# Two-layer gated recurrence and linear attention with routed expert feed-forward

A Trainium2 kernel in raw Bass, and a series of changes to it. Each change is traced through the code, then its result is given.

Each engine runs its own instruction queue, and counting semaphores are the only order between queues. After the first layer, which sorts rows by expert group, the second layer goes through steps k in which a front stage prepares sequence k while twenty expert units, u = 0 to 19, finish sequence j = k - 1. For each unit the tensor queue multiplies into one of three ring banks (`m_gu`), the scalar queue applies Silu (`m_sg`), the vector queue forms `h1` (`m_h`), the tensor queue turns it into bank 2 (`m_hT`), a copy fills `h1T` (`m_hTs`), and the down product accumulates in bank 3 (`m_y`). The scalar queue makes that copy, except for units 14 and 15, which the vector queue takes. Front stages sit at fixed u and pass normalised rows, projections and expert logits through banks 4 to 6.

## The inputs

The reference program's inputs, by name, type and shape:

~~~text
L0_attn_x: float32 [8, 512, 128]
L0_attn_Wg: float32 [128, 128]
L0_attn_bg: float32 [128]
L0_attn_Wv: float32 [128, 128]
L0_attn_bv: float32 [128]
L0_attn_Wd: float32 [128, 128]
L0_attn_bd: float32 [128]
L0_ffn_macro_w: float32 [128, 4]
L0_ffn_micro_w: float32 [4, 128, 2]
L0_ffn_gate_w: float32 [8, 128, 256]
L0_ffn_up_w: float32 [8, 128, 256]
L0_ffn_down_w: float32 [8, 256, 128]
L1_attn_Wq: float32 [128, 128]
L1_attn_bq: float32 [128]
L1_attn_Wk: float32 [128, 128]
L1_attn_bk: float32 [128]
L1_attn_Wv: float32 [128, 128]
L1_attn_bv: float32 [128]
L1_attn_Wo: float32 [128, 128]
L1_attn_bo: float32 [128]
L1_ffn_gate_w: float32 [8, 128]
L1_ffn_w1: float32 [8, 128, 128]
L1_ffn_w2: float32 [8, 128, 128]
L1_ffn_w3: float32 [8, 128, 128]
L1_ffn_w1s: float32 [1, 128, 128]
L1_ffn_w2s: float32 [1, 128, 128]
L1_ffn_w3s: float32 [1, 128, 128]
~~~

## The kernel

This version passes the check below. Parts that the changes do not touch are left out, as marked.

~~~python
from contextlib import ExitStack
import concourse.bass as bass
from concourse import mybir
ALU = mybir.AluOpType
ACT = mybir.ActivationFunctionType
AX_X = mybir.AxisListType.X
F32 = mybir.dt.float32
I32 = mybir.dt.int32
U32 = mybir.dt.uint32
P = 128
SEQS = 8
TPS = 4
SEQ = TPS * P
TILES = SEQS * TPS
HALVES = 2
HT = TILES // HALVES
HSEQ = SEQS // HALVES
GROUPS = 4
EPG = 2
F0 = 256
FT = HT + GROUPS - 1
SORTED = HALVES * FT
ROW = P + EPG
HC = EPG * F0 // P
E1 = 8
PAIRS = E1 // 2
UNITS = PAIRS + 1
USEQ = UNITS * TPS
GU0 = EPG * F0
W0 = 2 * GU0 + HC * P
NR = GROUPS + GROUPS * EPG
RING = 3
BANKS = (0, 1, 7)
SCORE_BANKS = (6, 4, 5, 6)
EXP_AT = 15
DVE_TURNS = (14, 15)
LN_EPS = 1e-5
TOPK_EPS = 1e-9
ATT_EPS = 1e-6
MAGIC = float(1 << 23)
C_ID, C_LOWER, C_CAUSAL, C_ONES = (i * P for i in range(4))
C_FALL = C_CAUSAL + SEQ
C_TILE = C_FALL + E1
CONSTS = C_TILE + FT
def gated_recurrent_moe_two_layers(
    nc, x, consts, router0, attn0_w, attn0_b, experts0,
    attn1_w, attn1_b, wo1, bo1, w13, w2, out,
):
    ctx = ExitStack()
    with ctx:
        def sb(name, shape, dt=F32):
            return ctx.enter_context(nc.sbuf_tensor(name, shape, dt))
        def sem(name):
            return ctx.enter_context(nc.semaphore(name))
        sorted_rows = nc.dram_tensor("sorted_rows", [SORTED * P, ROW], F32, kind="Internal").ap()
        sorted_y = nc.dram_tensor("sorted_y", [SORTED * P, P], F32, kind="Internal").ap()
        x_t = x.rearrange("b (t p) d -> b p t d", p=P)
        out_t = out.rearrange("b (t p) d -> (b t) p d", p=P)
        rows_t = sorted_rows.rearrange("(n p) c -> p n c", p=P)
        y_t = sorted_y.rearrange("(n p) c -> p n c", p=P)
        ps = ctx.enter_context(nc.psum_tensor("ps", [P, 8, 512], F32))
        cst = sb("cst", [P, CONSTS])
        ident = cst[:, C_ID:C_ID + P]
        lower = cst[:, C_LOWER:C_LOWER + P]
        ones = cst[:, C_ONES:C_ONES + P]
        fall = cst[:, C_FALL:C_FALL + E1]
        r0 = sb("r0", [P, NR])
        a0w = sb("a0w", [P, 3 * P])
        a0b = sb("a0b", [P, 3])
        a0bh = sb("a0bh", [P, 3])
        w0s = sb("w0s", [P, GROUPS * W0])
# ... lines 72 to 153 left out
        h1 = sb("h1", [P, RING, 2 * P])
        h1T = sb("h1T", [P, 2, 2 * P])
        gf = sb("gf", [P, 2, P])
        of = sb("of", [P, 2, P])
        xo = sb("xo", [P, 2, P])
        names = """dummy_set warm x_in consts_in attn0_in attn1_in experts0_in experts1_in zeroed zero_tile pool_const
# ... lines 160 to 162 left out
            f_row f_turned f_w f_xT f_gate f_up f_sg f_h f_hT f_hTs f_down f_y gathered
            c_chain c_gy c_var c_rstd c_xn c_turned c_xT c_copy c_q c_k c_lin c_expq c_qkT
            c_v c_lg c_lgm c_exp c_scores c_a c_at c_num c_den c_s1
            m_gu m_sg m_h m_hT m_hTs m_y m_gf m_of m_xo""".split()
        s = {n: sem(n) for n in names}
        sorted_in = [sem(f"sorted_in{h}") for h in range(HALVES)]
        y_stored = [sem(f"y_stored{h}") for h in range(HALVES)]
        o_stored = [sem(f"o_stored{i}") for i in range(2)]
        def wait(eng, name, value):
            if not (isinstance(value, int) and value <= 0):
                eng.wait_ge(s[name] if isinstance(name, str) else name, value)
        FREE = 16
        scattered = [sem(f"scattered{h}") for h in range(HALVES)]
        def tile_of(tiles, n):
            return tiles[bass.ds(n, 1)].rearrange("o p c -> (o p) c")
        def seq_of(tiles, q):
            return tiles[:, bass.ds(q * TPS, TPS), :]
        def tile_at(tiles, n):
            return tiles[:, bass.ds(n, 1), :].rearrange("p o c -> p (o c)")
        def before_in_ring(j, u):
            if u >= RING:
                return USEQ * j + u - RING + 1
            if isinstance(j, int) and j == 0:
                return 0
            return USEQ * (j - 1) + max(v for v in range(USEQ) if v % RING == u) + 1
        block = ctx.enter_context(nc.Block())
        @block.sync
# ... lines 190 to 225 left out
        def _(pool):
# ... lines 227 to 245 left out
            def gather(b):
                if b % HSEQ == 0:
                    pool.wait_ge(y_stored[b // HSEQ], 16)
                if b > 0:
                    pool.wait_ge(s["gathered"], 16 * TPS * b)
                for t in range(TPS * b, TPS * (b + 1)):
                    pool.indirect_dma_start(
                        ya[:, t, :], None, sorted_y[0:FT * P * (b // HSEQ + 1)],
                        bass.IndirectOffsetOnAxis(ap=slot[:, t:t + 1], axis=0)).then_inc(s["gathered"], 16)
            def row_at_hand(n, par):
                wait(pool, "f_turned", n - 1)
                wait(pool, "f_w", n - 1)
                pool.tensor_copy(srow[:, par, :], tile_at(sorted_sb, n)).then_inc(s["f_row"], 1)
            def rows_at_hand(i):
                for par in range(2):
                    row_at_hand(2 * i + par, par)
# ... lines 262 to 274 left out
            for b in range(SEQS):
# ... lines 276 to 280 left out
                for t in range(TPS):
                    if b > 0:
                        pool.wait_ge(s["m_gu"], USEQ * (b - 1) + UNITS * (t + 1))
                    pool.tensor_copy(xc[:, t, :], xn1T[:, t * P:(t + 1) * P]).then_inc(s["c_copy"], 1)
        @block.scalar
        def _(act):
            act.wait_ge(s["dummy_set"], 1)
            nc.scalar.activation(dummy[:, 1:2], dummy[:, 0:1], ACT.Silu).then_inc(s["warm"], 1)
            def xnT_out(h, j):
                act.wait_ge(s["turned"], HSEQ * h + j + 1)
                q = HSEQ * h + j
                nc.scalar.copy(xnT[:, q * SEQ:(q + 1) * SEQ], ps[:, j, :]).then_inc(s["xnT_ready"], 1)
            def lgT_out(h, j):
                act.wait_ge(s["routed"], HSEQ * h + j + 1)
                if HSEQ * h + j >= 2:
                    act.wait_ge(s["lg_turned"], HSEQ * h + j - 1)
                nc.scalar.copy(lgT[:, j % 2, :], ps[0:NR, 4 + j % 2, :]).then_inc(s["lgT_ready"], 1)
# ... lines 298 to 313 left out
            def rec_tanh(q, par):
                act.wait_ge(s["rec_mm"], q + 1)
                wait(act, "rec_scan", q - 1)
                nc.scalar.activation(tg[:, par, :], ps[:, 3 * par, :], ACT.Tanh, bias=a0bh[:, 0:1], scale=0.5)
                nc.scalar.activation(tv[:, par, :], ps[:, 3 * par + 1, :], ACT.Tanh, bias=a0b[:, 1:2])
                nc.scalar.activation(td[:, par, :], ps[:, 3 * par + 2, :], ACT.Tanh, bias=a0bh[:, 2:3],
                                     scale=0.5).then_inc(s["rec_act"], 1)
            def rec_out(q, par):
                act.wait_ge(s["rec_turned"], q + 1)
                nc.scalar.copy(seq_of(sT, q), ps[:, 6 + par, :].rearrange("p (t d) -> p t d", d=P)).then_inc(s["rec_out"], 1)
            def rec_pair(i):
                rec_tanh(2 * i, 0)
                if not (isinstance(i, int) and i == 0):
                    rec_out(2 * i - 1, 1)
                rec_tanh(2 * i + 1, 1)
                rec_out(2 * i, 0)
            rec_pair(0)
            with act.Fori(1, SEQS // 2) as i:
                rec_pair(i)
            rec_out(SEQS - 1, 1)
            def sxT_out(n, par):
                act.wait_ge(s["f_turned"], n + 1)
                nc.scalar.copy(sxT[:, par, :], ps[:, 7, 0:P]).then_inc(s["f_xT"], 1)
            def gate_silu(n, par):
                act.wait_ge(s["f_gate"], n + 1)
                wait(act, "f_h", n - 1)
                nc.scalar.activation(sg0[:, par, :], ps[:, par, :], ACT.Silu).then_inc(s["f_sg"], 1)
            def h0T_out(n, par):
                act.wait_ge(s["f_hT"], n + 1)
                nc.scalar.copy(h0T[:, par, :], ps[:, 4 + par, :]).then_inc(s["f_hTs"], 1)
            def experts0_slot(n, par, before=1, after=1):
                gate_silu(n, par)
                if after:
                    sxT_out(n + 1, 1 - par)
                if before:
                    h0T_out(n - 1, 1 - par)
            sxT_out(0, 0)
            experts0_slot(0, 0, before=0)
            experts0_slot(1, 1)
            with act.Fori(1, SORTED // 2 - 1) as i:
                experts0_slot(2 * i, 0)
                experts0_slot(2 * i + 1, 1)
            experts0_slot(SORTED - 2, 0)
            experts0_slot(SORTED - 1, 1, after=0)
            h0T_out(SORTED - 1, 1)
            def front(k, u):
                if u == 0:
                    act.wait_ge(s["gathered"], 16 * TPS * (k + 1))
                    nc.scalar.activation(gy[:, :].rearrange("p (t d) -> p t d", d=P), seq_of(ya, k),
                                         ACT.Silu).then_inc(s["c_gy"], 1)
                if u == 8:
                    act.wait_ge(s["c_turned"], k + 1)
                    wait(act, "c_copy", TPS * k)
                    nc.scalar.copy(xn1T[:, :], ps[:, 4, :]).then_inc(s["c_xT"], 1)
                for at_u, i, name in ((10, 0, "c_q"), (11, 1, "c_k")):
                    if u == at_u:
                        act.wait_ge(s[name], k + 1)
                        nc.scalar.activation(linq[:, i, :], ps[:, 5 + i, :], ACT.Identity,
                                             bias=a1b1[:, i:i + 1]).then_inc(s["c_lin"], 1)
                if u == EXP_AT:
                    act.wait_ge(s["c_lin"], 2 * (k + 1))
                    for i in range(2):
                        nc.scalar.activation(expq[:, i, :], linq[:, i, :], ACT.Exp,
                                             bias=minus_one[:, 0:1]).then_inc(s["c_expq"], 1)
                    act.wait_ge(s["c_lgm"], k + 1)
                    nc.scalar.activation(e1[:, :, :], lg[:, :, :], ACT.Exp).then_inc(s["c_exp"], 1)
            def unit_silu(j, u):
                t, p = divmod(u, UNITS)
                n = USEQ * j + u
                if u == 0:
                    act.wait_ge(s["c_scores"], j + 1)
                act.wait_ge(s["m_gu"], n + 1)
                wait(act, "m_h", before_in_ring(j, u))
                bank = ps[:, BANKS[u % RING], :]
                if p < PAIRS:
                    for e in range(2):
                        last = nc.scalar.activation(sg1[:, u % RING, e * P:(e + 1) * P], bank[:, e * P:(e + 1) * P],
                                                    ACT.Silu, scale=score[:, t, 2 * p + e:2 * p + e + 1])
                else:
                    last = nc.scalar.activation(sg1[:, u % RING, 0:P], bank[:, 0:P], ACT.Silu)
                last.then_inc(s["m_sg"], 1)
            def unit_hT(j, u):
                n = USEQ * j + u
                w = 2 * P if u % UNITS < PAIRS else P
                act.wait_ge(s["m_hT"], n + 1)
                if u - 1 in DVE_TURNS:
                    act.wait_ge(s["m_hTs"], n)
                nc.scalar.copy(h1T[:, u % 2, 0:w], ps[:, 2, 0:w]).then_inc(s["m_hTs"], 1)
            def final_silu(j, t):
                act.wait_ge(s["m_y"], USEQ * j + UNITS * (t + 1))
                if t >= 2:
                    act.wait_ge(s["m_of"], TPS * j + t - 1)
                else:
                    wait(act, "m_of", TPS * j + t - 1)
                nc.scalar.activation(gf[:, t % 2, :], ps[:, 3, 0:P], ACT.Silu).then_inc(s["m_gf"], 1)
            def step(k, fronts=True, tiles=True, before=True):
                for u in range(USEQ):
                    if tiles:
                        unit_silu(k - 1, u)
                        if (before or u >= 2) and u - 2 not in DVE_TURNS:
                            unit_hT(k - 1, u - 2)
                        if (u - 2) % UNITS == 0 and (before or u > 2):
                            final_silu(k - 1, (u - 2) // UNITS - 1)
                    if fronts:
                        front(k, u)
            act.wait_ge(s["bias1_ready"], 1)
            act.wait_ge(s["pool_const"], 3)
            step(0, tiles=False)
            step(1, before=False)
            with act.Fori(2, SEQS) as k:
                step(k)
            step(SEQS, fronts=False)
            unit_hT(SEQS - 1, USEQ - 2)
            unit_hT(SEQS - 1, USEQ - 1)
            final_silu(SEQS - 1, TPS - 1)
        @block.tensor
        def _(pe):
            pe.wait_ge(s["consts_in"], 32)
            def turn_xn(h, j):
                pe.wait_ge(s["normed"], HSEQ * h + j + 1)
                for t in range(TPS):
                    last = pe.transpose(ps[:, j, t * P:(t + 1) * P], xnb[:, TPS * j + t, :], ident)
                last.then_inc(s["turned"], 1)
            def route(h, j):
                q = HSEQ * h + j
                pe.wait_ge(s["xnT_ready"], q + 1)
                if q >= 2:
                    pe.wait_ge(s["lgT_ready"], q - 1)
                pe.matmul(ps[0:NR, 4 + j % 2, :], r0[:, :], xnT[:, q * SEQ:(q + 1) * SEQ],
                          start=True, stop=True).then_inc(s["routed"], 1)
            def turn_logits(h, j):
                pe.wait_ge(s["lgT_ready"], HSEQ * h + j + 1)
                if h > 0 and j == 0:
                    pe.wait_ge(s["scored"], h)
                for t in range(TPS):
                    c = (TPS * j + t) * NR
                    last = pe.transpose(ps[:, 6, c:c + NR], lgT[:, j % 2, t * P:(t + 1) * P], ident[0:NR, 0:NR])
                last.then_inc(s["lg_turned"], 1)
# ... lines 452 to 468 left out
            def rec_project(q, par):
                wait(pe, "rec_act", q - 1)
                for i in range(3):
                    last = pe.matmul(ps[:, 3 * par + i, :], a0w[:, i * P:(i + 1) * P],
                                     xnT[:, bass.ds(q * SEQ, SEQ)], start=True, stop=True)
                last.then_inc(s["rec_mm"], 1)
            def rec_turn(q, par):
                pe.wait_ge(s["rec_scan"], q + 1)
                for t in range(TPS):
                    last = pe.transpose(ps[:, 6 + par, t * P:(t + 1) * P], scan[:, par, t * P:(t + 1) * P], ident)
                last.then_inc(s["rec_turned"], 1)
            def rec_pair(i):
                rec_project(2 * i, 0)
                if not (isinstance(i, int) and i == 0):
                    rec_turn(2 * i - 1, 1)
                rec_project(2 * i + 1, 1)
                rec_turn(2 * i, 0)
# ... lines 486 to 498 left out
            def group_of(reg):
                return pe.snap(reg, min_val=0, max_val=(GROUPS - 1) * W0)
            def turn_rows(n, par):
                pe.wait_ge(s["f_row"], n + 1)
                pe.transpose(ps[:, 7, 0:P], srow[:, par, 0:P], ident).then_inc(s["f_turned"], 1)
            def gate(n, par):
                g = group_of(at_hand[par])
                pe.wait_ge(s["f_xT"], n + 1)
                pe.matmul(ps[:, par, :], sxT[:, par, :], w0s[:, bass.ds(g, GU0)],
                          start=True, stop=True).then_inc(s["f_gate"], 1)
            def up(n, par):
                g = group_of(at_hand[par])
                pe.matmul(ps[:, 2 + par, :], sxT[:, par, :], w0s[:, bass.ds(g + GU0, GU0)],
                          start=True, stop=True).then_inc(s["f_up"], 1)
            def turn_h0(n, par):
                pe.wait_ge(s["f_h"], n + 1)
                for c in range(HC):
                    last = pe.transpose(ps[:, 4 + par, c * P:(c + 1) * P], h0[:, par, c * P:(c + 1) * P], ident)
                last.then_inc(s["f_hT"], 1)
            def down(n, par):
                g = group_of(behind[par])
                pe.wait_ge(s["f_hTs"], n + 1)
                wait(pe, "f_y", n)
                for c in range(HC):
                    last = pe.matmul(ps[:, 6, 0:P], h0T[:, par, c * P:(c + 1) * P],
                                     w0s[:, bass.ds(g + 2 * GU0 + c * P, P)], start=(c == 0), stop=(c == HC - 1))
                last.then_inc(s["f_down"], 1)
            def experts0_slot(n, par, before=2, after=1):
                gate(n, par)
                if before > 1:
                    down(n - 2, par)
                pe.reg_mov(behind[par], at_hand[par])
                if after:
                    turn_rows(n + 1, 1 - par)
                up(n, par)
                if after:
                    pe.reg_load(at_hand[1 - par], group[0:1, bass.ds(n + 1, 1)])
                if before > 0:
                    turn_h0(n - 1, 1 - par)
            pe.reg_load(at_hand[0], group[0:1, 0:1])
            turn_rows(0, 0)
            pe.wait_ge(s["fused_out"], 1)
            experts0_slot(0, 0, before=0)
            experts0_slot(1, 1, before=1)
            with pe.Fori(1, SORTED // 2 - 1) as i:
                experts0_slot(2 * i, 0)
                experts0_slot(2 * i + 1, 1)
            experts0_slot(SORTED - 2, 0)
            experts0_slot(SORTED - 1, 1, after=0)
            down(SORTED - 2, 0)
            turn_h0(SORTED - 1, 1)
            down(SORTED - 1, 1)
            pe.wait_ge(s["experts1_in"], 16 * 3)
            pe.wait_ge(s["f_y"], SORTED)
            def front(k, u):
                if u == 8:
                    pe.wait_ge(s["c_xn"], k + 1)
                    for t in range(TPS):
                        last = pe.transpose(ps[:, 4, t * P:(t + 1) * P], xn1[:, t, :], ident)
                    last.then_inc(s["c_turned"], 1)
                if u == 10:
                    pe.wait_ge(s["c_xT"], k + 1)
                    wait(pe, "c_s1", k)
                    pe.matmul(ps[:, 5, :], a1w[:, 0:P], xn1T[:, :], start=True, stop=True).then_inc(s["c_q"], 1)
                if u == 11:
                    pe.matmul(ps[:, 6, :], a1w[:, P:2 * P], xn1T[:, :], start=True, stop=True).then_inc(s["c_k"], 1)
                for at_u, bank, pair in ((12, 4, 0), (13, 5, 1)):
                    if u == at_u:
                        if pair:
                            pe.wait_ge(s["c_lin"], 2 * k + 1)
                        for t in (2 * pair, 2 * pair + 1):
                            o = (t % 2) * (P + E1)
                            last = pe.matmul(ps[:, bank, o:o + P + E1], xn1T[:, t * P:(t + 1) * P], vg_w[:, :],
                                             start=True, stop=True)
                        last.then_inc(s["c_v"], 1)
            def scores(k, sr):
                if sr == 0:
                    pe.wait_ge(s["c_qkT"], 2 * (k + 1))
                    pe.wait_ge(s["c_lg"], 2 * (k + 1))
                if sr == 3:
                    pe.wait_ge(s["c_at"], TPS * k + 1)
                pe.matmul(ps[:, SCORE_BANKS[sr], 0:SEQ - sr * P], kT[:, sr * P:(sr + 1) * P], qT[:, sr * P:SEQ],
                          start=True, stop=True).then_inc(s["c_a"], 1)
            def attend(j):
                pe.wait_ge(s["c_at"], TPS * (j + 1))
                for c in range(TPS):
                    o = (c % 2) * (P + 1)
                    for sr in range(c + 1):
                        last = pe.matmul(ps[:, 5 + c // 2, o:o + P + 1], at[:, sr, c * P:(c + 1) * P], vo[:, sr, :],
                                         start=(sr == 0), stop=(sr == c))
                last.then_inc(s["c_num"], 1)
            def unit_gu(j, u):
                t, p = divmod(u, UNITS)
                w = 4 * P if p < PAIRS else 2 * P
                if p == 0:
                    pe.wait_ge(s["c_copy"], TPS * j + t + 1)
                wait(pe, "m_h", before_in_ring(j, u))
                pe.matmul(ps[:, BANKS[u % RING], 0:w], xc[:, t, :], w13s[:, 4 * P * p:4 * P * p + w],
                          start=True, stop=True).then_inc(s["m_gu"], 1)
            def unit_turn(j, u):
                n = USEQ * j + u
                pe.wait_ge(s["m_h"], n + 1)
                wait(pe, "m_hTs", n)
                for e in range(2 if u % UNITS < PAIRS else 1):
                    last = pe.transpose(ps[:, 2, e * P:(e + 1) * P], h1[:, u % USEQ % RING, e * P:(e + 1) * P], ident)
                last.then_inc(s["m_hT"], 1)
            def unit_down(j, u):
                t, p = divmod(u, UNITS)
                n = USEQ * j + u
                pe.wait_ge(s["m_hTs"], n + 1)
                if p == 0:
                    pe.wait_ge(s["m_gf"], FREE + TPS * j + t)
                for e in range(2 if p < PAIRS else 1):
                    last = pe.matmul(ps[:, 3, 0:P], h1T[:, u % 2, e * P:(e + 1) * P],
                                     w2s[:, (2 * p + e) * P:(2 * p + e + 1) * P],
                                     start=(p == 0 and e == 0), stop=(p == PAIRS))
                last.then_inc(s["m_y"], 1)
            def step(k, fronts=True, tiles=True, before=True):
                for u in range(USEQ):
                    if tiles:
                        unit_gu(k - 1, u)
                        if before or u >= 2:
                            unit_turn(k - 1, u - 2)
                        if 1 <= u <= TPS:
                            scores(k - 1, u - 1)
                        if before or u >= 3:
                            unit_down(k - 1, u - 3)
                        if u == TPS + 2:
                            attend(k - 1)
                    if fronts:
                        front(k, u)
            step(0, tiles=False)
            step(1, before=False)
            with pe.Fori(2, SEQS) as k:
                step(k)
            step(SEQS, fronts=False)
            unit_turn(SEQS - 1, USEQ - 2)
            unit_down(SEQS - 1, USEQ - 3)
            unit_turn(SEQS - 1, USEQ - 1)
            unit_down(SEQS - 1, USEQ - 2)
            unit_down(SEQS - 1, USEQ - 1)
        @block.vector
        def _(dve):
            chain = [0]
            def link(ins):
                chain[0] += 1
                ins.then_inc(s["chain"], 1)
                dve.wait_ge(s["chain"], chain[0])
# ... lines 647 to 650 left out
            def stats(h):
                dve.wait_ge(s["x_in"], 16 * HSEQ * (h + 1))
                for i in range(2):
                    r = range(2 * TPS * i, 2 * TPS * (i + 1))
                    for t in r:
                        last = nc.vector.bn_stats(st[:, t, :], xa[:, HT * h + t, :])
                    link(last)
                    for t in r:
                        last = nc.vector.bn_aggr(mv[:, t, :], st[:, t, :])
                    link(last)
                    nc.vector.tensor_scalar(var[:, r.start:r.stop], mv[:, r.start:r.stop, 1], LN_EPS, None,
                                            ALU.add).then_inc(s["vars"], 1)
            def normalise(h):
                if h > 0:
                    dve.wait_ge(s["turned"], HSEQ * h)
                    dve.wait_ge(s["rows_ready"], HSEQ * h)
                for j in range(HSEQ):
                    if j % 2 == 0:
                        dve.wait_ge(s["rstds"], 2 * h + j // 2 + 1)
                    for t in range(TPS * j, TPS * (j + 1)):
                        last = nc.vector.tensor_scalar(xnb[:, t, :], xa[:, HT * h + t, :], mv[:, t, 0:1], rstd[:, t:t + 1],
                                                       ALU.subtract, ALU.mult)
                    last.then_inc(s["normed"], 1)
# ... lines 674 to 736 left out
            def rec_scan(q, par):
                dve.wait_ge(s["rec_act"], q + 1)
                nc.vector.tensor_scalar(td[:, par, :], td[:, par, :], 0.499, 0.5, ALU.mult, ALU.add).then_inc(s["rec_x"], 1)
                nc.vector.scalar_tensor_tensor(tg[:, par, :], tg[:, par, :], 1.0, tv[:, par, :],
                                               ALU.add, ALU.mult).then_inc(s["rec_x"], 1)
                dve.wait_ge(s["rec_x"], 2 * q + 2)
                wait(dve, "rec_turned", q - 1)
                nc.vector.tensor_tensor_scan(scan[:, par, :], td[:, par, :], tg[:, par, :], 0.0,
                                             ALU.mult, ALU.add).then_inc(s["rec_scan"], 1)
            def rec_pair(i):
                rec_scan(2 * i, 0)
                rec_scan(2 * i + 1, 1)
# ... lines 749 to 752 left out
            nc.vector.tensor_copy(vg_w[:, 0:P], ps[:, 6, 0:P])
            nc.vector.tensor_copy(bv_wo[:, :], ps[:, 6, P:2 * P]).then_inc(s["fused_out"], 1)
            def weights(n, par):
                dve.wait_ge(s["f_row"], n + 1)
                wait(dve, "f_h", n - 1)
                nc.vector.tensor_copy(sw[:, par, :], srow[:, par, P:ROW]).then_inc(s["f_w"], 1)
            def hidden(n, par):
                dve.wait_ge(s["f_sg"], n + 1)
                wait(dve, "f_hT", n - 1)
                dve.wait_ge(s["f_w"], n + 1)
                dve.wait_ge(s["f_up"], n + 1)
                for e in range(EPG):
                    c = slice(e * F0, (e + 1) * F0)
                    last = nc.vector.scalar_tensor_tensor(h0[:, par, c], sg0[:, par, c], sw[:, par, e:e + 1],
                                                          ps[:, 2 + par, c], ALU.mult, ALU.mult)
                last.then_inc(s["f_h"], 1)
            def result(n):
                dve.wait_ge(s["f_down"], n + 1)
                nc.vector.tensor_copy(tile_at(sorted_sb, n)[:, 0:P], ps[:, 6, 0:P]).then_inc(s["f_y"], 1)
            def experts0_slot(n, par, before=2, after=1):
                if after:
                    weights(n + 1, 1 - par)
                if before > 1:
                    result(n - 2)
                hidden(n, par)
            weights(0, 0)
            experts0_slot(0, 0, before=0)
            experts0_slot(1, 1, before=1)
            with dve.Fori(1, SORTED // 2 - 1) as i:
                experts0_slot(2 * i, 0)
                experts0_slot(2 * i + 1, 1)
            experts0_slot(SORTED - 2, 0)
            experts0_slot(SORTED - 1, 1, after=0)
            result(SORTED - 2)
            result(SORTED - 1)
            R_AT = (1, 1, 1, 1, 0, 0, 0, 0, 0, 0, 0, 0, 0, 0, 1, 0, 0, 4, 4, 8)
            R_STEPS = sum(R_AT)
            def front(k, u):
                n = [R_STEPS * k + sum(R_AT[:u])]
                def then(ins):
                    n[0] = n[0] + 1
                    ins.then_inc(s["c_chain"], 1)
                    dve.wait_ge(s["c_chain"], n[0])
                by_expert = [P, TPS, E1]
                g3 = gy[:, :].rearrange("p (t d) -> p t d", d=P)
                if u == 0:
                    dve.wait_ge(s["c_gy"], k + 1)
                    then(nc.vector.tensor_tensor(g3, g3, seq_of(sT, k), ALU.mult))
                if u == 1:
                    then(nc.vector.scalar_tensor_tensor(seq_of(xa, k), g3, 0.5, seq_of(xa, k), ALU.mult, ALU.add))
                if u == 2:
                    for t in range(TPS):
                        last = nc.vector.bn_stats(st1[:, t, :], xa[:, bass.ds(k * TPS + t, 1), :].rearrange("p o d -> p (o d)"))
                    then(last)
                if u == 3:
                    for t in range(TPS):
                        last = nc.vector.bn_aggr(mv1[:, t, :], st1[:, t, :])
                    then(last)
                    nc.vector.tensor_scalar(var1[:, :], mv1[:, :, 1], LN_EPS, None, ALU.add).then_inc(s["c_var"], 1)
                if u == 5:
                    dve.wait_ge(s["c_rstd"], k + 1)
                    for t in range(TPS):
                        last = nc.vector.tensor_scalar(xn1[:, t, :], xa[:, bass.ds(k * TPS + t, 1), :].rearrange("p o d -> p (o d)"),
                                                       mv1[:, t, 0:1], rstd1[:, t:t + 1], ALU.subtract, ALU.mult)
                    last.then_inc(s["c_xn"], 1)
                for at_u, bank, pair in ((12, 4, 0), (13, 5, 1)):
                    if u == at_u:
                        dve.wait_ge(s["c_v"], 2 * k + pair + 1)
                        two = ps[:, bank, 0:2 * (P + E1)].rearrange("p (t c) -> p t c", c=P + E1)
                        nc.vector.tensor_tensor(vo[:, 2 * pair:2 * pair + 2, 0:P], two[:, :, 0:P],
                                                bv_wo[:, :].unsqueeze(1).broadcast_to([P, 2, P]), ALU.add)
                        nc.vector.tensor_copy(lg[:, 2 * pair:2 * pair + 2, :], two[:, :, P:P + E1]).then_inc(s["c_lg"], 1)
                if u == 14:
                    dve.wait_ge(s["c_lg"], 2 * (k + 1))
                    then(nc.vector.tensor_reduce(rm[:, :], lg[:, :, :], AX_X, ALU.max))
                    nc.vector.tensor_tensor(lg[:, :, :], lg[:, :, :], rm[:, :].unsqueeze(2).broadcast_to(by_expert),
                                            ALU.subtract).then_inc(s["c_lgm"], 1)
                for i, at_u in enumerate((16, 17)):
                    if u == at_u:
                        dve.wait_ge(s["c_expq"], 2 * k + i + 1)
                        nc.vector.scalar_tensor_tensor((qT, kT)[i][:, :], expq[:, i, :], 1.0, linq[:, i, :],
                                                       ALU.min, ALU.max).then_inc(s["c_qkT"], 1)
                if u == 17:
                    dve.wait_ge(s["c_exp"], k + 1)
                    then(nc.vector.tensor_reduce(rs[:, :], e1[:, :, :], AX_X, ALU.add))
                    then(nc.vector.reciprocal(rs[:, :], rs[:, :]))
                    then(nc.vector.tensor_tensor(pr[:, :, :], e1[:, :, :], rs[:, :].unsqueeze(2).broadcast_to(by_expert), ALU.mult))
                    then(nc.vector.tensor_reduce(rm[:, :], pr[:, :, :], AX_X, ALU.max))
                for at_u, src, oh in ((18, pr, oh1), (19, rq, oh2)):
                    if u == at_u:
                        if oh is oh2:
                            then(nc.vector.scalar_tensor_tensor(rq[:, :, :], oh1[:, :, :], -2.0, pr[:, :, :], ALU.mult, ALU.add))
                            then(nc.vector.tensor_reduce(rm[:, :], rq[:, :, :], AX_X, ALU.max))
                        then(nc.vector.tensor_tensor(oh[:, :, :], src[:, :, :], rm[:, :].unsqueeze(2).broadcast_to(by_expert), ALU.is_ge))
                        then(nc.vector.tensor_tensor(oh[:, :, :], oh[:, :, :], fall.unsqueeze(1).broadcast_to(by_expert), ALU.mult))
                        then(nc.vector.tensor_reduce(rs[:, :], oh[:, :, :], AX_X, ALU.max))
                        then(nc.vector.tensor_tensor(oh[:, :, :], oh[:, :, :], rs[:, :].unsqueeze(2).broadcast_to(by_expert), ALU.is_equal))
                if u == 19:
                    then(nc.vector.tensor_tensor(oh1[:, :, :], oh1[:, :, :], oh2[:, :, :], ALU.add))
                    then(nc.vector.tensor_tensor(pr[:, :, :], pr[:, :, :], oh1[:, :, :], ALU.mult))
                assert not isinstance(k, int) or n[0] == R_STEPS * k + sum(R_AT[:u + 1]), (u, n)
            def scores_out(k):
                nc.vector.tensor_copy(score[:, :, :], pr[:, :, :]).then_inc(s["c_scores"], 1)
            def masked(k, sr):
                dve.wait_ge(s["c_a"], TPS * k + sr + 1)
                w = SEQ - sr * P
                nc.vector.tensor_tensor(at[:, sr, sr * P:SEQ], ps[:, SCORE_BANKS[sr], 0:w], cst[:, C_CAUSAL:C_CAUSAL + w],
                                        ALU.mult).then_inc(s["c_at"], 1)
            def attention(j):
                dve.wait_ge(s["c_num"], j + 1)
                for i in range(2):
                    nc.vector.tensor_scalar(den[:, 2 * i:2 * i + 2],
                                            ps[:, 5 + i, 0:2 * (P + 1)].rearrange("p (t c) -> p t c", c=P + 1)[:, :, P],
                                            ATT_EPS, None, ALU.add).then_inc(s["c_den"], 1)
                dve.wait_ge(s["c_den"], 3 * j + 2)
                nc.vector.reciprocal(den[:, :], den[:, :]).then_inc(s["c_den"], 1)
                dve.wait_ge(s["c_den"], 3 * j + 3)
                for c in range(TPS):
                    o = (c % 2) * (P + 1)
                    last = nc.vector.scalar_tensor_tensor(s1[:, c, :], ps[:, 5 + c // 2, o:o + P], den[:, c:c + 1], bo[:, :],
                                                          ALU.mult, ALU.add)
                last.then_inc(s["c_s1"], 1)
            def unit(j, u):
                t, p = divmod(u, UNITS)
                n = USEQ * j + u
                w = 2 * P if p < PAIRS else P
                bank = ps[:, BANKS[u % RING], :]
                dve.wait_ge(s["m_sg"], n + 1)
                wait(dve, "m_hT", before_in_ring(j, u))
                for e in range(w // P):
                    c = slice(e * P, (e + 1) * P)
                    last = nc.vector.scalar_tensor_tensor(
                        h1[:, u % RING, c], sg1[:, u % RING, c], score[:, t, 2 * p + e:2 * p + e + 1] if p < PAIRS else 1.0,
                        bank[:, w + e * P:w + (e + 1) * P], ALU.mult, ALU.mult)
                last.then_inc(s["m_h"], 1)
            def unit_hT(j, u):
                n = USEQ * j + u
                w = 2 * P if u % UNITS < PAIRS else P
                dve.wait_ge(s["m_hT"], n + 1)
                nc.vector.tensor_copy(h1T[:, u % 2, 0:w], ps[:, 2, 0:w]).then_inc(s["m_hTs"], 1)
            def final(j, t):
                par = t % 2
                m = TPS * j + t
                dve.wait_ge(s["m_gf"], FREE + m + 1)
                if t == 0:
                    dve.wait_ge(s["c_s1"], j + 1)
                nc.vector.tensor_tensor(of[:, par, :], gf[:, par, :], s1[:, t % TPS, :], ALU.mult).then_inc(s["m_of"], 1)
                dve.wait_ge(s["m_of"], m + 1)
                dve.wait_ge(o_stored[par], FREE + 16 * (2 * j + t // 2))
                nc.vector.tensor_tensor(xo[:, par, :], of[:, par, :], tile_at(xa, m), ALU.add).then_inc(s["m_xo"], 1)
            def step(k, fronts=True, tiles=True, before=True):
                for u in range(USEQ):
                    if tiles:
                        if u == EXP_AT + 1:
                            for v in DVE_TURNS:
                                unit_hT(k - 1, v)
                        unit(k - 1, u)
                        if 1 <= u <= TPS:
                            masked(k - 1, u - 1)
                        if u == TPS + 3:
                            attention(k - 1)
                        if (u - 2) % UNITS == 0 and (before or u > 2):
                            final(k - 1, (u - 2) // UNITS - 1)
                    if fronts:
                        front(k, u)
                if fronts:
                    scores_out(k)
            step(0, tiles=False)
            step(1, before=False)
            with dve.Fori(2, SEQS) as k:
                step(k)
            step(SEQS, fronts=False)
            final(SEQS - 1, TPS - 1)
def kernel(**inputs):
    import numpy as np
    import concourse.bacc as bacc
    from concourse import mybir as mb
    from concourse.bass_utils import run_bass_kernel_spmd
    f = {k: np.asarray(v) for k, v in inputs.items()}
    cat = np.concatenate
    consts = np.zeros((P, CONSTS), np.float32)
    consts[:, C_ID:C_ID + P] = np.eye(P)
    consts[:, C_LOWER:C_LOWER + P] = np.triu(np.ones((P, P)), 1)
    consts[:, C_CAUSAL:C_CAUSAL + P] = np.triu(np.ones((P, P)))
    consts[:, C_ONES:C_FALL] = 1.0
    consts[:, C_FALL:C_FALL + E1] = np.arange(E1, 0, -1)
    consts[:, C_TILE:C_TILE + FT] = np.arange(FT)
    def columns(*names):
        return np.stack([f[n] for n in names], axis=1)
    ge = lambda w: w.reshape(GROUPS, EPG, P, F0).transpose(2, 0, 1, 3).reshape(P, GROUPS, EPG * F0)
    down = f["L0_ffn_down_w"].reshape(GROUPS, HC, P, P).transpose(2, 0, 1, 3).reshape(P, GROUPS, -1)
    experts0 = cat([ge(f["L0_ffn_gate_w"]), ge(f["L0_ffn_up_w"]), down], axis=2).reshape(P, -1)
    micro = f["L0_ffn_micro_w"].transpose(1, 0, 2).reshape(P, -1)
    pairs = lambda w: w.reshape(PAIRS, 2, P, P).transpose(2, 0, 1, 3).reshape(P, PAIRS, 2 * P)
    w13 = cat([cat([pairs(f["L1_ffn_w1"]), pairs(f["L1_ffn_w3"])], axis=2).reshape(P, -1),
               f["L1_ffn_w1s"][0], f["L1_ffn_w3s"][0], f["L1_ffn_gate_w"].T], axis=1)
    w2 = cat([f["L1_ffn_w2"].transpose(1, 0, 2).reshape(P, -1), f["L1_ffn_w2s"][0]], axis=1)
    arrays = {
# ... lines 951 to 959 left out
        "bo1": np.tile(f["L1_attn_bo"], (P, 1)),
# ... lines 961 to 965 left out
    for name, a in arrays.items():
        a = np.ascontiguousarray(a)
        named[f"in_{name}"] = a
        args.append(nc.dram_tensor(f"in_{name}", a.shape, mb.dt.from_np(a.dtype), kind="ExternalInput").ap())
    args.append(nc.dram_tensor("out_x", arrays["x"].shape, mb.dt.from_np(arrays["x"].dtype), kind="ExternalOutput").ap())
# ... lines 971 to 974 left out
~~~

## The check

Each version is built for the chip and then run in the instruction-level simulator with its race detector on. The run must end, and the outputs must be finite and agree with the reference within bounds. A version can fail by a data race (a PSUM bank conflict among them), a semaphore race, a deadlock, NaN or inf, wrong values, a read of memory that it has not written, or a refusal by the build. The simulator fills memory that was never written with NaN and refuses most reads of bytes that still belong to an earlier tile.

## Change 1, to the kernel above

~~~diff
--- before.py
+++ after.py
@@ -361,11 +361,11 @@
                     act.wait_ge(s["gathered"], 16 * TPS * (k + 1))
                     nc.scalar.activation(gy[:, :].rearrange("p (t d) -> p t d", d=P), seq_of(ya, k),
                                          ACT.Silu).then_inc(s["c_gy"], 1)
-                if u == 8:
+                if u == 10:
                     act.wait_ge(s["c_turned"], k + 1)
                     wait(act, "c_copy", TPS * k)
                     nc.scalar.copy(xn1T[:, :], ps[:, 4, :]).then_inc(s["c_xT"], 1)
-                for at_u, i, name in ((10, 0, "c_q"), (11, 1, "c_k")):
+                for at_u, i, name in ((13, 0, "c_q"), (14, 1, "c_k")):
                     if u == at_u:
                         act.wait_ge(s[name], k + 1)
                         nc.scalar.activation(linq[:, i, :], ps[:, 5 + i, :], ACT.Identity,
@@ -410,7 +410,7 @@
                 for u in range(USEQ):
                     if tiles:
                         unit_silu(k - 1, u)
-                        if (before or u >= 2) and u - 2 not in DVE_TURNS:
+                        if before or u >= 2:
                             unit_hT(k - 1, u - 2)
                         if (u - 2) % UNITS == 0 and (before or u > 2):
                             final_silu(k - 1, (u - 2) // UNITS - 1)
@@ -551,18 +551,18 @@
             pe.wait_ge(s["experts1_in"], 16 * 3)
             pe.wait_ge(s["f_y"], SORTED)
             def front(k, u):
-                if u == 8:
+                if u == 9:
                     pe.wait_ge(s["c_xn"], k + 1)
                     for t in range(TPS):
                         last = pe.transpose(ps[:, 4, t * P:(t + 1) * P], xn1[:, t, :], ident)
                     last.then_inc(s["c_turned"], 1)
-                if u == 10:
+                if u == 11:
                     pe.wait_ge(s["c_xT"], k + 1)
                     wait(pe, "c_s1", k)
                     pe.matmul(ps[:, 5, :], a1w[:, 0:P], xn1T[:, :], start=True, stop=True).then_inc(s["c_q"], 1)
-                if u == 11:
+                if u == 12:
                     pe.matmul(ps[:, 6, :], a1w[:, P:2 * P], xn1T[:, :], start=True, stop=True).then_inc(s["c_k"], 1)
-                for at_u, bank, pair in ((12, 4, 0), (13, 5, 1)):
+                for at_u, bank, pair in ((12, 4, 0), (14, 5, 1)):
                     if u == at_u:
                         if pair:
                             pe.wait_ge(s["c_lin"], 2 * k + 1)
@@ -785,7 +785,7 @@
             experts0_slot(SORTED - 1, 1, after=0)
             result(SORTED - 2)
             result(SORTED - 1)
-            R_AT = (1, 1, 1, 1, 0, 0, 0, 0, 0, 0, 0, 0, 0, 0, 1, 0, 0, 4, 4, 8)
+            R_AT = (1, 1, 0, 0, 1, 1, 0, 0, 0, 0, 0, 0, 0, 0, 0, 1, 0, 4, 4, 8)
             R_STEPS = sum(R_AT)
             def front(k, u):
                 n = [R_STEPS * k + sum(R_AT[:u])]
@@ -800,29 +800,29 @@
                     then(nc.vector.tensor_tensor(g3, g3, seq_of(sT, k), ALU.mult))
                 if u == 1:
                     then(nc.vector.scalar_tensor_tensor(seq_of(xa, k), g3, 0.5, seq_of(xa, k), ALU.mult, ALU.add))
-                if u == 2:
+                if u == 4:
                     for t in range(TPS):
                         last = nc.vector.bn_stats(st1[:, t, :], xa[:, bass.ds(k * TPS + t, 1), :].rearrange("p o d -> p (o d)"))
                     then(last)
-                if u == 3:
+                if u == 5:
                     for t in range(TPS):
                         last = nc.vector.bn_aggr(mv1[:, t, :], st1[:, t, :])
                     then(last)
                     nc.vector.tensor_scalar(var1[:, :], mv1[:, :, 1], LN_EPS, None, ALU.add).then_inc(s["c_var"], 1)
-                if u == 5:
+                if u == 8:
                     dve.wait_ge(s["c_rstd"], k + 1)
                     for t in range(TPS):
                         last = nc.vector.tensor_scalar(xn1[:, t, :], xa[:, bass.ds(k * TPS + t, 1), :].rearrange("p o d -> p (o d)"),
                                                        mv1[:, t, 0:1], rstd1[:, t:t + 1], ALU.subtract, ALU.mult)
                     last.then_inc(s["c_xn"], 1)
-                for at_u, bank, pair in ((12, 4, 0), (13, 5, 1)):
+                for at_u, bank, pair in ((13, 4, 0), (15, 5, 1)):
                     if u == at_u:
                         dve.wait_ge(s["c_v"], 2 * k + pair + 1)
                         two = ps[:, bank, 0:2 * (P + E1)].rearrange("p (t c) -> p t c", c=P + E1)
                         nc.vector.tensor_tensor(vo[:, 2 * pair:2 * pair + 2, 0:P], two[:, :, 0:P],
                                                 bv_wo[:, :].unsqueeze(1).broadcast_to([P, 2, P]), ALU.add)
                         nc.vector.tensor_copy(lg[:, 2 * pair:2 * pair + 2, :], two[:, :, P:P + E1]).then_inc(s["c_lg"], 1)
-                if u == 14:
+                if u == 15:
                     dve.wait_ge(s["c_lg"], 2 * (k + 1))
                     then(nc.vector.tensor_reduce(rm[:, :], lg[:, :, :], AX_X, ALU.max))
                     nc.vector.tensor_tensor(lg[:, :, :], lg[:, :, :], rm[:, :].unsqueeze(2).broadcast_to(by_expert),
@@ -885,11 +885,6 @@
                         h1[:, u % RING, c], sg1[:, u % RING, c], score[:, t, 2 * p + e:2 * p + e + 1] if p < PAIRS else 1.0,
                         bank[:, w + e * P:w + (e + 1) * P], ALU.mult, ALU.mult)
                 last.then_inc(s["m_h"], 1)
-            def unit_hT(j, u):
-                n = USEQ * j + u
-                w = 2 * P if u % UNITS < PAIRS else P
-                dve.wait_ge(s["m_hT"], n + 1)
-                nc.vector.tensor_copy(h1T[:, u % 2, 0:w], ps[:, 2, 0:w]).then_inc(s["m_hTs"], 1)
             def final(j, t):
                 par = t % 2
                 m = TPS * j + t
@@ -903,9 +898,6 @@
             def step(k, fronts=True, tiles=True, before=True):
                 for u in range(USEQ):
                     if tiles:
-                        if u == EXP_AT + 1:
-                            for v in DVE_TURNS:
-                                unit_hT(k - 1, v)
                         unit(k - 1, u)
                         if 1 <= u <= TPS:
                             masked(k - 1, u - 1)
~~~

The change moves several front stages on the scalar, tensor and vector queues to later u, rewrites R_AT to suit, and leaves every unit_hT copy to the scalar queue. Two things are to be checked: whether R_AT agrees at every u with the then calls that raise c_chain, and whether each wait between the moved front stages can be met without a cycle among the three queues.

The `then` calls number one each at u 0, 1, 4, 5 and 15, four at 17, four at 18 and eight at 19. `R_AT` holds 1, 1, 0, 0, 1, 1, nine zeros, 1, 0, 4, 4, 8, which sums to 21. So `c_chain` agrees with `n[0]` at every u.

Among the tiles, the tensor queue at u needs `m_h` of unit u - 2 and `m_hTs` of unit u - 3, the latter copied by the scalar queue at u - 1. Scalar tiles at u need tensor tiles at u, besides the `m_hTs` wait kept for units 15 and 16, which the scalar queue's own earlier copies meet, and vector tiles at u need scalar tiles at u. None needs a front of the same u.

The fronts then run upward: `c_xn` 8, `c_turned` 9, `c_xT` 10, `c_q` 11, `c_k` 12, `c_lin` 13 and 14, `c_v` 12 and 14, `c_lg` 13 and 15. At u == 15 the scalar queue waits for `c_lgm` from the vector front at 15. That front needs `c_v` from 14 and unit 15's `m_sg`, raised ahead of the scalar wait. Both `c_expq` increments precede that wait, so no circle closes.

Verdict: it passes the check.

Result: the version passed the check.

## Change 2, on top of change 1

~~~diff
--- before.py
+++ after.py
@@ -32,8 +32,6 @@
 RING = 3
 BANKS = (0, 1, 7)
 SCORE_BANKS = (6, 4, 5, 6)
-EXP_AT = 15
-DVE_TURNS = (14, 15)
 LN_EPS = 1e-5
 TOPK_EPS = 1e-9
 ATT_EPS = 1e-6
@@ -370,7 +368,7 @@
                         act.wait_ge(s[name], k + 1)
                         nc.scalar.activation(linq[:, i, :], ps[:, 5 + i, :], ACT.Identity,
                                              bias=a1b1[:, i:i + 1]).then_inc(s["c_lin"], 1)
-                if u == EXP_AT:
+                if u == 16:
                     act.wait_ge(s["c_lin"], 2 * (k + 1))
                     for i in range(2):
                         nc.scalar.activation(expq[:, i, :], linq[:, i, :], ACT.Exp,
@@ -396,8 +394,6 @@
                 n = USEQ * j + u
                 w = 2 * P if u % UNITS < PAIRS else P
                 act.wait_ge(s["m_hT"], n + 1)
-                if u - 1 in DVE_TURNS:
-                    act.wait_ge(s["m_hTs"], n)
                 nc.scalar.copy(h1T[:, u % 2, 0:w], ps[:, 2, 0:w]).then_inc(s["m_hTs"], 1)
             def final_silu(j, t):
                 act.wait_ge(s["m_y"], USEQ * j + UNITS * (t + 1))
~~~

The change moves the scalar queue's exponentials to u == 16, drops the constants EXP_AT and DVE_TURNS, and removes the m_hTs wait from unit_hT. Two things are to be checked: whether the vector wait on c_expq at u == 16 can be met without a cycle through c_lgm, and whether m_hTs counts units in order and h1T stays ordered without the removed wait.

At u == 16 the scalar front needs its own two `c_lin` increments and, after the `expq` activations, `c_lgm` from the vector front at u == 15. The vector front at 16 waits for `c_expq`. Ahead of it stands unit 16, needing `m_sg` 20j + 17, which the scalar queue raises before its front. The scalar copy of unit 14 needs the tensor turn at u == 16, which asks for `m_h` 20j + 15 from vector unit 14. Nothing on this path waits for the vector front at 16.

Only the scalar queue raises `m_hTs`, once per unit. Its copy of unit n waits for `m_hT` n + 1, and `unit_turn` raises that only after `wait(pe, "m_hTs", n)`. The removed wait is thus already implied, and counts come in order.

Slot `u % 2` of `h1T` was last read by the down product of unit n - 2, issued before the turn of unit n. The Trainium skill's "TensorE: Matmul & The Clock Gate" has matmuls complete in program order, so `m_hT` also covers that read. No printed line names the dropped constants.

Verdict: it passes the check.

Result: the version passed the check.

## Change 3, to the kernel above

~~~diff
--- before.py
+++ after.py
@@ -370,7 +370,7 @@
                         act.wait_ge(s[name], k + 1)
                         nc.scalar.activation(linq[:, i, :], ps[:, 5 + i, :], ACT.Identity,
                                              bias=a1b1[:, i:i + 1]).then_inc(s["c_lin"], 1)
-                if u == EXP_AT:
+                if u == 16:
                     act.wait_ge(s["c_lin"], 2 * (k + 1))
                     for i in range(2):
                         nc.scalar.activation(expq[:, i, :], linq[:, i, :], ACT.Exp,
@@ -396,8 +396,6 @@
                 n = USEQ * j + u
                 w = 2 * P if u % UNITS < PAIRS else P
                 act.wait_ge(s["m_hT"], n + 1)
-                if u - 1 in DVE_TURNS:
-                    act.wait_ge(s["m_hTs"], n)
                 nc.scalar.copy(h1T[:, u % 2, 0:w], ps[:, 2, 0:w]).then_inc(s["m_hTs"], 1)
             def final_silu(j, t):
                 act.wait_ge(s["m_y"], USEQ * j + UNITS * (t + 1))
~~~

The scalar queue's exponentials move to u == 16, and its unit_hT loses the m_hTs wait, while the vector queue still copies units 14 and 15. Two things are to be checked: whether the scalar copy of unit 16 is ordered after the vector increments of m_hTs through m_hT, and whether the vector wait on c_expq at u == 16 can be met without a cycle.

The scalar queue skips units 14 and 15, and its copy of unit 16 waits for `m_hT` 20j + 17. The tensor turn that raises it waits for `m_hTs` 20j + 16. Units up to 13 give 20j + 14, and the vector copies give the other two. The scalar queue cannot supply either, since its next increment is unit 16 itself. So both vector reads of bank 2 have finished before the turn writes bank 2 and before the scalar queue reads it. The vector copy of 14 likewise follows scalar copy 13, through the turn that waits for 20j + 14.

`EXP_AT` is still 15, so the vector queue at u == 16 copies 14 and 15, forms unit 16, then waits for `c_expq`. Those copies need turns 14 and 15, which ask for `m_h` up to 20j + 16 and `m_hTs` up to 20j + 15. Vector unit 15, scalar copy 13 at u == 15 and the vector copy of 14 raise these. Unit 16 needs `m_sg` 20j + 17, raised before the scalar front at 16. That front needs only its own `c_lin` and `c_lgm` from the vector front at 14. The waits form no circle.

Verdict: it passes the check.

Result: the version passed the check.
